# A change to a kernel

A Trainium2 kernel in raw Bass. Each change is traced through the code before it is run; then its result is given, and at the end why.

## The inputs

From the reference program:

~~~python
kernel_name = 'mk_conv_seq_d2_conv_nchw64_d1e6c0'
~~~

The reference program's inputs, by name, type and shape:

~~~text
x: float32 [16, 64, 128, 128]
L0_conv_lpf: float32 [7]
L1_conv_fg_w1: float32 [16, 64]
L1_conv_fg_w2: float32 [64, 16]
L1_conv_q_w: float32 [64, 64]
L1_conv_q_b: float32 [64]
L1_conv_sr1_w: float32 [64, 64, 8, 8]
L1_conv_sr1_b: float32 [64]
L1_conv_ln1_g: float32 [64]
L1_conv_ln1_b: float32 [64]
L1_conv_kv1_w: float32 [64, 128]
L1_conv_kv1_b: float32 [128]
L1_conv_sr2_w: float32 [64, 64, 16, 16]
L1_conv_sr2_b: float32 [64]
L1_conv_ln2_g: float32 [64]
L1_conv_ln2_b: float32 [64]
L1_conv_kv2_w: float32 [64, 128]
L1_conv_kv2_b: float32 [128]
L1_conv_dw_w: float32 [64, 1, 3, 3]
L1_conv_proj_w: float32 [64, 64]
L1_conv_proj_b: float32 [64]
~~~

## The kernel

This version passes the check below. Parts that the changes do not touch are left out, as marked.

~~~python
from contextlib import ExitStack
import numpy as np
import concourse.bass as bass
from concourse import mybir
F32 = mybir.dt.float32
BF16 = mybir.dt.bfloat16
ALU = mybir.AluOpType
ACT = mybir.ActivationFunctionType
AX = mybir.AxisListType
B, C, S = 16, 64, 128
NPIX = S * S
HALF = NPIX // 2
RANK = NPIX // 2
KH = 65
STEPS = 26
WAITS = 4
AHEAD = 2
WEIGHS = (2, 4, 7)
STAGES = {(0, 2): (1, 0, 6), (0, 6): (1, 1, 6), (1, 4): (1, 2, 6), (1, 9): (1, 3, 7),
          **{(8 * g - 12 + j, 9): (g, j, 7) for g in (2, 3) for j in range(4)}}
LOADS = {u: 2 if u == 2 else 4 * u - 8 for u in range(2, 8)}
NP = 3
CUTS = [HALF * i // NP for i in range(NP + 1)]
MIDS = [a + int(0.46 * (b - a)) for a, b in zip(CUTS, CUTS[1:])]
SIGNED = sum(b - m for m, b in zip(MIDS, CUTS[1:]))
FEWER = 2.0 * (RANK - SIGNED)
P = C // 2
MID = 5
BIG = 2.0 ** 100
SMALL = {}
# ... lines 31 to 39 left out
NSMALL = _off
SIGNALS = (
# ... lines 42 to 44 left out
    "av inv_ps rr xi_ps xf xt_ps xfd xfa "
    "q_ps qh qr qm ql c1_ps c2_ps kd ka kp kg "
    "mx_ps mx m8 lay_ps mr sc_ps ex va_ps vm vx pv_ps ou den_ps rc on ot_ps ox zb po_ps zo "
    "in_w1 in_xc0 in_xc1 in_w20 in_w21 in_w22 in_qs0 in_qs1 in_qs2 in_m0 in_m1 "
    "in_xh0 in_xh1 in_xh2 in_xh3 in_xh4 in_xh5 in_xh6 in_xh7 in_c stored"
).split()
def program(nc, xa, xb, lev, msel, xh, small, sr1w, sr2w, out, nb=B):
    ctx = ExitStack()
    with ctx:
        def sb(name, shape, dt=F32):
            return ctx.enter_context(nc.sbuf_tensor(name, shape, dt))
        cst = sb("cst", [128, NSMALL])
        R5 = sb("R5", [128, 2048])
# ... lines 58 to 60 left out
        Z = sb("Z", [128, C, S])
        R4 = sb("R4", [128, 8448])
        W = sb("Wk", [128, 3072])
        st = sb("st", [128, 88])
        sB = sb("sB", [128, C])
        ones = sb("ones", [64, 128])
        row = sb("row", [1, 128])
        selk = sb("selk", [64, 3, 4, 96], BF16)
        KST = sb("KST", [104, 4, 320], BF16)
        identb = sb("identb", [128, 128], BF16)
        pairb = sb("pairb", [128, 64], BF16)
        ps = ctx.enter_context(nc.psum_tensor("ps", [128, 8, 512], F32))
        def c(name, rows=128):
            o, w = SMALL[name]
            return cst[0:rows, o:o + w]
        xc = R6[:, :]
        junk = R5[:, 0:1024].bitcast(BF16)
        junka = R5[:, 1024:2048].bitcast(BF16)
        MF = [W[:, 256 * i:256 * i + 256].bitcast(BF16) for i in range(2)]
        TF = [W[:, 512 + 512 * i:1024 + 512 * i] for i in range(2)]
        dg = W[0:64, 2560:2624]
        XH = [(R4, R2)[k // 4][:, o:o + 1024].rearrange("p (c w) -> p c w", c=8)
              for k, o in enumerate([0, 1024, 2048, 3072, 4352, 5376, 6400, 7424])]
        SP = R1[:, 0:2 * C * KH].rearrange("p (c s k) -> p c s k", c=C, s=2)
        MAG = R4[:, 0:66 * C].rearrange("p (k c) -> p k c", c=C)
        GATE = R4[:, 66 * C:132 * C].rearrange("p (c k) -> p c k", c=C)
        MAGT = R2[:, 0:33 * 128]
        HID = R2[:, 33 * 128:33 * 128 + 1152]
        XF = R2[:, 0:S * C].rearrange("p (w c) -> p w c", c=C)
        XFT = R4[:, 0:64 * S].rearrange("p (v h) -> p v h", h=S)
        PB = R1[:, :].rearrange("p (b k n) -> p b k n", b=2, k=10)
        T1 = [R1[:, 532 * i:532 * i + 532].rearrange("p (h c n) -> p h c n", h=2, c=2) for i in range(2)]
        Y = [R1[:, 1064 + 1024 * i:2088 + 1024 * i].rearrange("p (j n) -> p j n", j=2) for i in range(2)]
        VT = [R1[:, 3112 + 512 * i:3624 + 512 * i] for i in range(2)]
        V = [R1[:, 4136 + 1024 * i:5160 + 1024 * i].rearrange("p (h g n) -> p h g n", h=2, g=4) for i in range(2)]
        XR = R4[:, 4224:4320].rearrange("p (g w) -> p g w", w=6)
        T1R = R4[0:96, 4320:4581]
        YR = R4[0:80, 4581:4842]
        RB = [R4[:, 4842 + 192 * i:5034 + 192 * i].rearrange("p (h g w) -> p h g w", h=2, w=6) for i in range(2)]
        T1M = [R4[:, 5226 + 80 * i:5306 + 80 * i].rearrange("p (g y) -> p g y", y=MID) for i in range(2)]
        YM = R4[:, 5386:5546].rearrange("p (j n) -> p j n", j=2)
        BD = R4[0:80, 5546:5626].rearrange("p (g y) -> p g y", y=MID)
        VM = R4[0:80, 5626:5754]
        ZM = [R4[0:96, 5754 + 128 * i:5882 + 128 * i] for i in range(2)]
        ZS = R1[:, 6184:8232].rearrange("p (g w) -> p g w", g=16)
        SQR = [W[:, 260 * i:260 * i + 260].rearrange("p (g k) -> p g k", g=4) for i in range(2)]
        SQI = [W[:, 520 + 260 * i:780 + 260 * i].rearrange("p (g k) -> p g k", g=4) for i in range(2)]
        S1 = [W[:, 1040 + 520 * i:1560 + 520 * i].rearrange("p (g h k) -> p g h k", g=4, h=2) for i in range(2)]
        GG = [W[:, 520 * i:520 * i + 520].rearrange("p (g s k) -> p g s k", g=4, s=2) for i in range(2)]
        RR = [W[:, 1040 + 512 * i:1552 + 512 * i] for i in range(2)]
        XS, XQ, XN, KK = (R2[0:64, 320 * i:320 * i + 320] for i in range(4))
        VS = R2[0:64, 1280:1664]
        KS = R2[0:64, 1664:2144].bitcast(BF16).rearrange("p (l k) -> p l k", l=3)
        VX = R2[:, 2944:3328].rearrange("p (b k) -> p b k", b=12)
        XP = R2[:, 2944:3264]
        VP1 = R2[0:64, 2144:2468].rearrange("p (a b) -> p a b", a=18)
        VP2 = R2[0:64, 2468:2568].rearrange("p (a b) -> p a b", a=10)
        QL = [R2[:, 3328:4352].bitcast(BF16), R2[:, 0:1024].bitcast(BF16)]
        TAP1 = R1[:, 0:2048].rearrange("p (t o) -> p t o", o=64)
        TAP2 = R1[:, 2048:10240].rearrange("p (t o) -> p t o", o=64)
        QH = [R5[:, 0:1024].bitcast(BF16), R4[:, 0:1024].bitcast(BF16)]
        QM = [R5[:, 1024:2048].bitcast(BF16), R4[:, 1024:2048].bitcast(BF16)]
        QS = [R6[0:104, 4096 * i:4096 * i + 4096].bitcast(BF16)
              .rearrange("p (h n) -> p h n", h=4) for i in range(2)]
        QS.append(R2[0:104, 4352:8448].bitcast(BF16).rearrange("p (h n) -> p h n", h=4))
        MX = [R2[:, 2576 + 16 * i:2592 + 16 * i].rearrange("p (a b) -> p a b", a=4) for i in range(2)]
        M8 = [R2[:, 2608 + 16 * i:2624 + 16 * i].bitcast(BF16).rearrange("p (a b c) -> p a b c", a=4, c=2)
              for i in range(2)]
        RD = [R2[:, 2640 + 16 * i:2656 + 16 * i] for i in range(2)]
        MR = [W[0:8, 2560 + 256 * i:2816 + 256 * i].bitcast(BF16) for i in range(2)]
        OR = [W[:, 512 * i:512 * i + 512] for i in range(2)]
        ON = W[:, 1024:1280]
        OX = W[:, 1280:1536]
        RS = [W[:, 1536 + 512 * i:2048 + 512 * i] for i in range(2)]
        (up_ps, t1, tm, yw_ps, yr, dn_ps, vt, tr_ps, vv, vr, z_ps, zz, xr, ru_ps, rt, rw_ps, ry, rd_ps, rb,
# ... lines 136 to 138 left out
         av, inv_ps, rr, xi_ps, xf, xt_ps, xfd, xfa,
         q_ps, qh, qr, qm, ql, c1_ps, c2_ps, kd, ka, kp, kg,
         mx_ps, mx, m8, lay_ps, mr, sc_ps, ex, va_ps, vm, vx, pv_ps, ou, den_ps, rc, on, ot_ps, ox, zb, po_ps, zo,
         in_w1, in_xc0, in_xc1, in_w20, in_w21, in_w22, in_qs0, in_qs1, in_qs2, in_m0, in_m1,
         *in_xh, in_c, stored) = signals = [ctx.enter_context(nc.semaphore(n)) for n in SIGNALS]
        zst = [zst0, zst1, zst2, zst3]
        in_xc, in_w2, in_qs, in_m = [in_xc0, in_xc1], [in_w20, in_w21, in_w22], [in_qs0, in_qs1, in_qs2], [in_m0, in_m1]
        ut = c("ut")
        NU = 8
        NT = 4 * NU
        o9, _ = SMALL["dw"]
        segs = ((0, 256, "1", VP1, 16), (256, 320, "2", VP2, 8))
        lo, cnt, gg, hi = st[:, 0:1], st[:, 80:88], st[:, 9:10], st[:, 11:12]
# ... lines 152 to 154 left out
        def P0(n, rows=128):
            return ps[0:rows, 7, 496:496 + n]
        class Bank7:
            def __init__(self):
                self.reader, self.asked = None, 0
            def free(self, e):
                if self.reader:
                    e.wait_ge(*self.reader)
            def ask(self):
                self.asked += 1
                self.reader = (md_g, self.asked)
        def pe_median(e, b7):
            for _ in range(2):
                yield
            e.wait_ge(md_v, 1)
            b7.free(e)
            e.matmul(P0(1), lhsT=c("swap"), rhs=pm[:, 0:1], start=True, stop=True).then_inc(md_p, 1)
# ... lines 172 to 178 left out
                e.matmul(P0(2 * NP), lhsT=c("pair"), rhs=cnt[:, 0:2 * NP], start=True, stop=False)
                e.matmul(P0(NP), lhsT=c("pair"), rhs=cnt[:, 0:NP], start=False, stop=True).then_inc(md_p, 1)
                b7.ask()
            for i in range(17):
                if i < 16:
                    e.wait_ge(md_ta, i + 1)
                    b7.free(e)
                    for q in range(4):
                        j = q % 2
                        op = e.matmul(ps[64 * j:64 * j + 64, 7, 336:464], lhsT=pairb[:, :], rhs=MF[i % 2][:, 128 * q:128 * q + 128],
                                      start=i == 0 and q < 2, stop=i == 15 and q > 1)
                    op.then_inc(md_fs, 1)
                yield
                if i > 0:
# ... lines 193 to 203 left out
            b7.free(e)
            e.matmul(P0(1, 64), lhsT=row[0:1, 0:64], rhs=ones[0:1, 0:1], start=True, stop=True).then_inc(md_p, 1)
            b7.ask()
            yield
# ... lines 208 to 225 left out
        def pool_median(e):
            for _ in range(2):
                yield
            for k in range(STEPS):
# ... lines 230 to 233 left out
                if k:
                    e.wait_ge(md_raise, k)
                e.tensor_scalar(lift, gg, FEWER, BIG, ALU.is_lt, ALU.mult).then_inc(md_lift, 1)
                e.wait_ge(md_lift, 2 * k + 1)
                e.tensor_tensor(lift, lift, mid, ALU.add).then_inc(md_lift, 1)
            for i in range(17):
                if i < 16:
                    e.wait_ge(md_ta, i + 1)
                    if i > 1:
                        e.wait_ge(md_mm, i - 1)
                    e.tensor_tensor(TF[i % 2], MF[i % 2], xc[:, 512 * i:512 * i + 512], ALU.add).then_inc(md_tb, 1)
                yield
                if i > 0:
                    yield
            yield
            yield
        def largest(e, k):
            e.tensor_reduce(m1[:, k:k + 1], xc[:, 2048 * k:2048 * k + 2048], axis=AX.X, op=ALU.max,
                            apply_absolute_value=True).then_inc(md_max, 1)
        def dve_median(e, before):
            for k in (2, 3):
                largest(e, k)
                yield
            e.wait_ge(md_max, before + 2)
            e.tensor_reduce(pm[:, 0:1], m1, axis=AX.X, op=ALU.max).then_inc(md_v, 1)
            e.memset(mids[:, 0:1], 0.0)
            e.wait_ge(md_p, 1)
            e.tensor_copy(other[:, 0:1], P0(1)).then_inc(md_g, 1)
            e.wait_ge(md_g, 1)
            e.tensor_tensor(hi, other[:, 0:1], pm[:, 0:1], ALU.max).then_inc(md_got, 1)
            e.wait_ge(md_got, 1)
            e.tensor_scalar(hs, c("halves"), hi, None, ALU.mult).then_inc(md_v, 1)
            for k in range(STEPS):
                mid, then = mids[:, k % 2:k % 2 + 1], mids[:, (k + 1) % 2:(k + 1) % 2 + 1]
                e.wait_ge(md_v, 2 + k)
                for i in range(NP):
                    o0, o1 = CUTS[i], MIDS[i]
# ... lines 271 to 274 left out
                    if i == 1 and k:
                        e.wait_ge(md_lift, 2 * k)
                        e.tensor_tensor(hi, hi, lift, ALU.min).then_inc(md_raise, 1)
                    yield
                e.wait_ge(md_p, 2 + k)
                e.tensor_reduce(gg, P0(2 * NP), axis=AX.X, op=ALU.add).then_inc(md_g, 1)
                if k < STEPS - 1:
                    e.wait_ge(md_g, 2 + k)
                    e.tensor_scalar(uu, gg, FEWER, hs[:, k + 1:k + 2], ALU.is_lt, ALU.mult).then_inc(md_got, 1)
                    e.wait_ge(md_got, 2 + k)
                    e.scalar_tensor_tensor(then, uu, hs[:, k + 2:k + 3], mid, ALU.subtract, ALU.add).then_inc(md_v, 1)
            e.wait_ge(md_lift, 2 * STEPS)
            e.tensor_tensor(hi, hi, lift, ALU.min).then_inc(md_v, 1)
            e.wait_ge(md_v, STEPS + 2)
            for i in range(17):
                if i < 16:
                    if i > 1:
                        e.wait_ge(md_tb, i - 1)
                        e.wait_ge(md_fs, i - 1)
                    e.tensor_scalar(MF[i % 2], xc[:, 512 * i:512 * i + 512], hi, BIG, ALU.is_le, ALU.mult).then_inc(md_ta, 1)
                yield
                if i > 0:
                    e.wait_ge(md_tb, i)
                    e.tensor_reduce(mm[:, i - 1:i], TF[(i - 1) % 2], axis=AX.X, op=ALU.min).then_inc(md_mm, 1)
                    yield
            e.wait_ge(md_fs, 16)
            e.tensor_reduce(cnt[:, 0:1], ps[:, 7, 336:464], axis=AX.X, op=ALU.add).then_inc(md_r, 1)
            e.wait_ge(md_mm, 16)
            e.tensor_reduce(pm[:, 0:1], mm, axis=AX.X, op=ALU.min).then_inc(md_row, 1)
            e.wait_ge(md_p, STEPS + 2)
            e.tensor_scalar(gg, P0(1), (RANK + 0.5) * BIG, None, ALU.is_ge).then_inc(md_g, 1)
            e.wait_ge(md_p, STEPS + 3)
            e.tensor_copy(row[:, :], ps[0:1, 7, 384:512]).then_inc(md_g, 1)
            e.wait_ge(md_g, STEPS + 3)
            e.tensor_tensor(row[:, 0:64], row[:, 0:64], row[:, 64:128], ALU.min).then_inc(md_row, 1)
            yield
            v2, q = st[0:64, 44:45], st[0:64, 45:46]
            e.wait_ge(md_p, STEPS + 4)
            e.tensor_tensor(v2, P0(1, 64), hi[0:64], ALU.subtract).then_inc(md_g, 1)
            e.tensor_scalar(gg[0:64], gg[0:64], -0.5, 0.5, ALU.mult, ALU.add).then_inc(md_got, 1)
            e.wait_ge(md_got, STEPS + 1)
            e.tensor_tensor(v2, v2, gg[0:64], ALU.mult).then_inc(md_got, 1)
# ... lines 317 to 325 left out
        def load_next(e, it, half):
            src = (xa, xb)[half][bass.ds(it, 1), :, :, :].rearrange("a c t n -> (a t) c n")
            for t in range(2):
                e.dma_start(xc[64 * t:64 * t + 64, 4096 * half:4096 * half + 4096], src[t, :, :]).then_inc(in_xc[half], 16)
        def load_image(e, it, k):
            xr_ = xh[bass.ds(it, 1), :, :].rearrange("a h n -> (a h) n")
            e.dma_start(XH[k].rearrange("p c w -> p (c w)"), xr_[:, 1024 * k:1024 * k + 1024]).then_inc(in_xh[k], 16)
        def add_median(e, k):
            e.tensor_tensor(XH[k], XH[k], sB[:, 8 * k:8 * k + 8].unsqueeze(2).to_broadcast([128, 8, 128]), ALU.add)
        def load_unit(e, u, a=0, b=24):
            g, par, k = u // 2, u % 2, u % 3
            e.wait_ge(ql, 4 * g + 4)
            if u >= 3:
                e.wait_ge(sc_ps, 40 * (u - 2))
            for n in range(a, b):
                r, h = n // 4, n % 4
                r0 = 64 * par + 16 * h
                e.dma_start(QS[k][16 * r:16 * r + 16, h, :],
                            (QH, QH, QH, QM, QM, QL)[r][g == 2][r0:r0 + 16, :]).then_inc(in_qs[k], 16)
        def loaded(u):
            return 16 * 24 * (u // 3 + 1)
        def free_levels(e, g):
            for u in {1: (0, 1), 3: (2, 3)}.get(g, ()):
                e.wait_ge(in_qs[u % 3], loaded(u))
        def tensor(e):
            b7 = Bank7()
            med = pe_median(e, b7)
            def slot(n):
                for _ in range(n):
                    next(med, None)
            def rest_up(b):
                e.wait_ge(xr, b + 1)
                b7.free(e)
                e.matmul(ps[0:96, 7, 0:261], lhsT=XR.rearrange("p g w -> p (g w)"), rhs=ut[:, 0:261],
                         start=True, stop=True).then_inc(ru_ps, 1)
                b7.reader = (rt, b + 1)
            def rest_across(b):
                b7.free(e)
                e.wait_ge(rt, b + 1)
                e.matmul(ps[0:80, 7, 0:261], lhsT=c("ur", 96), rhs=T1R, start=True, stop=True).then_inc(rw_ps, 1)
                b7.reader = (ry, b + 1)
            def rest_down(b):
                b7.free(e)
                e.wait_ge(ry, b + 1)
                for h in range(2):
                    op = e.matmul(ps[:, 7, 96 * h:96 * h + 96], lhsT=YR[:, 133 * h:133 * h + 128], rhs=c("dbd", 80),
                                  start=True, stop=True)
                op.then_inc(rd_ps, 1)
                b7.reader = (rb, b + 1)
            def mid_up(b):
                b7.free(e)
                e.wait_ge(tm, 8 * b + 8)
                for j in range(2):
                    op = e.matmul(ps[:, 7, 80 * j:80 * j + 80], lhsT=ut[:, 133 * j:133 * j + 128],
                                  rhs=T1M[b % 2].rearrange("p g y -> p (g y)"), start=True, stop=True)
                op.then_inc(mw_ps, 1)
                b7.reader = (my, b + 1)
            def mid_across(b):
                b7.free(e)
                e.wait_ge(my, b + 1)
                e.wait_ge(mb, b + 1)
                e.matmul(ps[0:80, 7, 0:128], lhsT=BD.rearrange("p g y -> p (g y)"), rhs=c("dxr", 80), start=True, stop=False)
                for j in range(2):
                    op = e.matmul(ps[0:80, 7, 64 * j:64 * j + 64], lhsT=YM[:, j, :], rhs=c(f"d{j}"), start=False, stop=j == 1)
                op.then_inc(mv_ps, 1)
                b7.reader = (mq, b + 1)
            def mid_down(b):
                b7.free(e)
                e.wait_ge(mq, b + 1)
                e.matmul(ps[0:96, 7, 0:128], lhsT=c("dbz", 80), rhs=VM, start=True, stop=True).then_inc(mz_ps, 1)
                b7.reader = (mzz, b + 1)
# ... lines 397 to 543 left out
                    else:
                        e.wait_ge(sig, 9)
                    e.matmul(ps[:, 2 + k, :], lhsT=c("edft"), rhs=RR[k], start=True, stop=True).then_inc(xi_ps, 1)
            e.wait_ge(xf, 16)
            for grp in range(16):
                k = grp % 4
                if grp > 3:
# ... lines 551 to 556 left out
                    op = e.transpose(ps[:, k, 128 * i:128 * i + 128], XF[:, 2 * v:2 * v + 2, :].rearrange("p w c -> p (w c)"),
                                     c("ident"))
                op.then_inc(xt_ps, 1)
                slot(1)
            b6, b7 = [(xfd, 8)], [(md_end, 1)]
            def stage(g, j, bk):
                v0 = 16 * g + 4 * j
                bank = b7 if bk == 7 else b6
                e.wait_ge(*bank[0])
                if g == 0:
                    e.wait_ge(xfa, 8)
                e.matmul(ps[:, bk, :], lhsT=c("qw"), rhs=XFT[:, v0:v0 + 4, :], start=True, stop=True).then_inc(q_ps, 1)
                bank[0] = (qr, 4 * g + j + 1)
            def conv2(part):
                for x in range(32 * part, 32 * part + 32):
                    i, j, r = x // 8, x % 8, 64 * (x % 2)
                    if x in (0, 33, 65):
                        e.wait_ge(in_w2[x // 32], 16)
                    op = e.matmul(ps[r:r + 64, 1, 0:64].rearrange("p (a b) -> p a b", a=8), lhsT=TAP2[:, x, :],
                                  rhs=XFT[:, j::8, i::16], start=x < 2, stop=x >= 126)
                    if x == 127:
                        op.then_inc(c2_ps, 1)
            stage(0, 0, 6)
            e.wait_ge(in_w1, 16)
            e.wait_ge(xfd, 8)
            e.wait_ge(xfa, 8)
            for n in range(32):
                i, j, r = n // 4, n % 4, 64 * (n % 2)
                op = e.matmul(ps[r:r + 64, 0, 0:256].rearrange("p (a b) -> p a b", a=16), lhsT=TAP1[:, n, :],
                              rhs=XFT[:, j::4, i::8], start=n < 2, stop=n >= 30)
            op.then_inc(c1_ps, 1)
            slot(4)
            for j in range(1, 4):
                stage(0, j, 6)
                conv2(j - 1)
                slot(4)
            conv2(3)
            for _ in med:
                pass
            e.wait_ge(kd, 2)
            e.wait_ge(ka, 1)
            e.matmul(ps[0:64, 2, 0:320], lhsT=c("pair")[:, 0:64], rhs=XP, start=True, stop=True).then_inc(kp, 1)
# ... lines 599 to 617 left out
            def maxima(u, s4, i):
                g, h0, blk_, bq = 32 * u + 8 * s4 + i, 2 * (i % 2), i // 2, i % 2
                if i == 0 and s4 == 0:
                    e.wait_ge(in_qs[u % 3], loaded(u))
                if g > 1:
                    e.wait_ge(mx, g - 1)
                for r in range(2):
                    q = QS[u % 3][0:96, h0 + r, 512 * s4 + 128 * blk_:512 * s4 + 128 * blk_ + 128]
                    op = e.matmul(ps[:, 2 + 2 * bq + r, 0:320], lhsT=q, rhs=KST[0:96, h0 + r, :], start=True, stop=True)
                op.then_inc(mx_ps, 1)
            def lay_max(t):
                pb = ps[:, 6, 0:256].bitcast(BF16)
                e.wait_ge(m8, 2 * t + 2)
                e.wait_ge(*b6[0])
                for i in range(4):
                    op = e.transpose(pb[0:8, 128 * i:128 * i + 128], M8[t % 2][:, i, :, :].rearrange("p a b -> p (a b)"),
                                     identb[:, :])
                op.then_inc(lay_ps, 1)
                b6[0] = (mr, t + 1)
# ... lines 637 to 652 left out
            def values():
                e.wait_ge(kg, 35)
                for i in range(3):
                    op = e.transpose(ps[:, 7, 64 * i:64 * i + 64], VS[:, 128 * i:128 * i + 128], c("ident", 64)[:, 0:64])
                op.then_inc(va_ps, 1)
                b7[0] = (vx, 1)
# ... lines 659 to 672 left out
            def denominators(t):
                e.wait_ge(ou, t + 1)
                e.wait_ge(*b6[0])
                for i in range(4):
                    op = e.transpose(ps[:, 6, 128 * i:128 * i + 128], OR[t % 2][:, 128 * i:128 * i + 128], c("ident"))
                op.then_inc(den_ps, 1)
                b6[0] = (on, t + 1)
            def turn_back(t):
                e.wait_ge(on, t + 1)
                e.wait_ge(*b6[0])
                for i in range(2):
                    op = e.transpose(ps[:, 6, 128 * i:128 * i + 128], ON[:, 128 * i:128 * i + 128], c("ident"))
                op.then_inc(ot_ps, 1)
                b6[0] = (ox, t + 1)
            def project_out(t):
                e.wait_ge(ox, t + 1)
                for i in range(2):
                    op = e.matmul(ps[:, 6, 128 * i:128 * i + 128], lhsT=OX[:, 128 * i:128 * i + 128], rhs=c("pw"),
                                  start=True, stop=True)
                op.then_inc(po_ps, 1)
                b6[0] = (zo, t + 1)
# ... lines 694 to 719 left out
        def vector(e):
            med = dve_median(e, 0)
            def slot(n):
                for _ in range(n):
                    next(med, None)
            for n in range(P + 5):
# ... lines 726 to 745 left out
                if 0 <= m < P and m % 2:
                    gq = m // 2
                    e.wait_ge(z_ps, gq + 1)
                    if gq == 0:
                        e.wait_ge(stored, 16)
                    e.tensor_copy(Z[:, 4 * gq:4 * gq + 4, :], ps[:, 6, :].rearrange("p (g w) -> p g w", g=4)).then_inc(zz, 1)
                m = n - 3
                if 0 <= m < P:
                    gq, o = m // 2, 2 * (m % 2)
                    e.wait_ge(tr_ps, m + 1)
                    if gq > 1:
                        e.wait_ge(z_ps, gq - 1)
                    e.tensor_copy(V[gq % 2][:, :, o:o + 2, :],
                                  ps[:, 5, :].rearrange("p (c h n) -> p h c n", c=2, h=2)).then_inc(vv, 1)
# ... lines 760 to 793 left out
            for n in range(18):
                if n < 16:
# ... lines 796 to 801 left out
                        e.wait_ge(inv_ps, n - 1)
                    e.tensor_tensor(GG[k], SP[:, s4, :, :], GATE[:, s4, 0:65].unsqueeze(2).to_broadcast([128, 4, 2, 65]),
                                    ALU.mult).then_inc(av, 1)
                m = n - 2
                if 0 <= m:
                    e.wait_ge(xi_ps, m + 1)
                    e.tensor_tensor(XF[:, :, 4 * m:4 * m + 4].rearrange("p w g -> p g w"),
                                    ps[:, 2 + m % 2, :].rearrange("p (g w) -> p g w", g=4), Z[:, 4 * m:4 * m + 4, :],
                                    ALU.add).then_inc(xf, 1)
            for grp in range(0, 16, 2):
                e.wait_ge(xt_ps, grp + 1)
                if grp == 0:
                    e.wait_ge(av, 16)
                e.tensor_copy(XFT[:, 4 * grp:4 * grp + 4, :],
                              ps[:, grp % 4, :].rearrange("p (v h) -> p v h", h=S)).then_inc(xfd, 1)
                slot(2)
            def stage(g, j, bk):
                o = 512 * j
                e.wait_ge(qh, 4 * g + j + 1)
                if 4 * g + j > 1:
                    e.wait_ge(ql, 4 * g + j - 1)
                e.scalar_tensor_tensor(RS[j % 2], ps[:, bk, :], c("qb"), QH[g == 2][:, o:o + 512],
                                       ALU.add, ALU.subtract).then_inc(qr, 1)
            for j in range(4):
                stage(0, j, 6)
                zj = Z[:, :, 32 * j:32 * j + 32]
                if j == 0:
                    e.wait_ge(xf, 16)
                e.tensor_tensor(zj, zj, c("pb").unsqueeze(2).to_broadcast([128, C, 32]), ALU.add).then_inc(zb, 1)
                slot(4)
            for _ in med:
                pass
            e.wait_ge(xt_ps, 16)
            e.memset(R2[0:64, 2144:2568], 0.0).then_inc(kd, 1)
            e.wait_ge(c2_ps, 1)
            e.tensor_copy(XP[:, 256:320], ps[:, 1, 0:64]).then_inc(kd, 1)
            e.wait_ge(kp, 1)
            e.tensor_scalar(XS[:, 0:256], ps[0:64, 2, 0:256], c("sr1b", 64), None, ALU.add)
            e.tensor_scalar(XS[:, 256:320], ps[0:64, 2, 256:320], c("sr2b", 64), None, ALU.add).then_inc(kd, 1)
            e.wait_ge(kp, 2)
            e.tensor_tensor(XS[:, :], XS[:, :], ps[0:64, 0, 0:320], ALU.subtract).then_inc(kd, 1)
            e.wait_ge(kd, 4)
            e.tensor_tensor(XQ[:, :], XS[:, :], XS[:, :], ALU.mult).then_inc(kd, 1)
            e.wait_ge(kp, 3)
            e.tensor_scalar(XQ[:, :], ps[0:64, 1, 0:320], 1e-5, None, ALU.add).then_inc(kd, 1)
            e.wait_ge(ka, 2)
            e.reciprocal(XQ[:, :], XQ[:, :]).then_inc(kd, 1)
            e.wait_ge(kd, 7)
            e.tensor_tensor(XN[:, :], XS[:, :], XQ[:, :], ALU.mult).then_inc(kd, 1)
            e.wait_ge(kd, 8)
            for s0, s1_, n, vp, w in segs:
# ... lines 853 to 866 left out
            def maxima(u, s4, i):
                g, h0, blk_, bq = 32 * u + 8 * s4 + i, 2 * (i % 2), i // 2, i % 2
                e.wait_ge(mx_ps, g + 1)
                e.tensor_reduce(MX[(4 * u + s4) % 2][:, blk_, h0:h0 + 2], ps[:, 2 + 2 * bq:4 + 2 * bq, 0:320],
                                axis=AX.X, op=ALU.max).then_inc(mx, 1)
            def split_max(t):
                k = t % 2
                e.wait_ge(mx, 8 * t + 8)
                if t > 1:
                    e.wait_ge(lay_ps, t - 1)
                e.tensor_copy(M8[k][:, :, :, 0], MX[k]).then_inc(m8, 1)
                e.wait_ge(m8, 2 * t + 1)
                e.tensor_tensor(M8[k][:, :, :, 1], MX[k], M8[k][:, :, :, 0], ALU.subtract).then_inc(m8, 1)
# ... lines 880 to 895 left out
            def denominators(t):
                heads = ps[:, 6, :].rearrange("p (a d) -> p a d", a=16)
                e.wait_ge(den_ps, t + 1)
                e.reciprocal(RD[t % 2], heads[:, :, 16]).then_inc(rc, 1)
                if t:
                    e.wait_ge(ot_ps, t)
                e.wait_ge(rc, t + 1)
                e.tensor_tensor(ON.rearrange("p (a d) -> p a d", a=16), heads[:, :, 0:16],
                                RD[t % 2].unsqueeze(2).to_broadcast([128, 16, 16]), ALU.mult).then_inc(on, 1)
            def project_out(t):
                u, s4 = t // 4, t % 4
                w0 = 2 * (16 * (u // 2) + 4 * s4) + u % 2
                zo_ = Z[:, :, w0:w0 + 7:2]
                e.wait_ge(po_ps, t + 1)
                if t == 0:
                    e.wait_ge(zb, 4)
                e.tensor_tensor(zo_, ps[:, 6, 0:256].rearrange("p (w c) -> p c w", w=4), zo_, ALU.add).then_inc(zo, 1)
# ... lines 913 to 937 left out
            def slot(n):
                for _ in range(n):
                    next(med, None)
# ... lines 941 to 1018 left out
            def stage(g, j, bk):
                o = 512 * j
                e.wait_ge(q_ps, 4 * g + j + 1)
                if j == 0:
                    free_levels(e, g)
                e.activation(QH[g == 2][:, o:o + 512], ps[:, bk, :], ACT.Identity, bias=c("qb")).then_inc(qh, 1)
# ... lines 1025 to 1039 left out
            def lay_max(t):
                pb = ps[:, 6, 0:256].bitcast(BF16)
                e.wait_ge(lay_ps, t + 1)
                if t > 1:
                    e.wait_ge(in_m[t % 2], 16 * (t // 2))
                e.activation(MR[t % 2], pb[0:8, :], ACT.Copy).then_inc(mr, 1)
# ... lines 1046 to 1070 left out
        def gpsimd(e):
            med = pool_median(e)
            def slot(n):
                for _ in range(n):
                    next(med, None)
            def gather(b):
                if b:
                    e.wait_ge(ru_ps, b)
                for i in range(2):
                    op = e.tensor_copy(XR[:, 8 * i:8 * i + 8, :], XH[2 * b + i][:, :, 61:67])
                op.then_inc(xr, 1)
            gather(0)
            e.memset(ZS, 0.0).then_inc(zcl, 1)
            for n in range(P + 5):
# ... lines 1085 to 1108 left out
                if n >= 12 and n % 8 > 3:
# ... lines 1110 to 1112 left out
                    for q in range(i, i + 1 if b < 3 else 4):
                        rows = Z[:, 16 * b + 4 * q:16 * b + 4 * q + 4, :]
                        e.tensor_tensor(rows, rows, ZS[:, 4 * q:4 * q + 4, :], ALU.add).then_inc(zad, 1)
                slot(1 if n >= P or n % 4 == 0 and n > 8 else 0)
            for n in range(17):
                slot(1)
                m = n - 1
                if m >= 0:
                    k = m % 2
                    e.wait_ge(im, m + 1)
                    e.tensor_tensor(SQI[k], SP[:, 4 * m:4 * m + 4, 1, :], SP[:, 4 * m:4 * m + 4, 1, :], ALU.mult).then_inc(sqi, 1)
                    e.wait_ge(sqi, m + 1)
                    e.wait_ge(sq, m + 1)
                    e.tensor_tensor(MAG[:, 0:65, 4 * m:4 * m + 4].rearrange("p k g -> p g k"), SQR[k], SQI[k],
                                    ALU.add).then_inc(mag, 1)
            slot(18)
            slot(16)
            def stage(g, j, bk):
                o = 512 * j
                mid, low = QM[g == 2][:, o:o + 512], QL[g == 2][:, o:o + 512]
                e.wait_ge(qr, 4 * g + j + 1)
                if j == 0:
                    free_levels(e, g)
                e.tensor_copy(mid, RS[j % 2]).then_inc(qm, 1)
                e.wait_ge(qm, 4 * g + j + 1)
                e.tensor_tensor(low, RS[j % 2], mid, ALU.subtract).then_inc(ql, 1)
            for j in range(4):
                stage(0, j, 6)
                slot(4)
            for _ in med:
                pass
            steps = 0
            e.wait_ge(ka, 4)
            for i, (s0, s1_, n, vp, w) in enumerate(segs):
                dst = (VS[:, 0:256] if n == "1" else VS[:, 256:320]).rearrange("p (a b) -> p a b", a=w)
                for t9 in range(9):
                    dx, dy = t9 // 3, t9 % 3
                    sc = cst[0:64, o9 + 3 * dy + dx:o9 + 3 * dy + dx + 1]
                    part = (XS, XN)[t9 % 2][:, 0:w * w].rearrange("p (a b) -> p a b", a=w) if t9 else dst
                    e.tensor_scalar(part, vp[:, dx:dx + w, dy:dy + w], sc, None, ALU.mult).then_inc(kg, 1)
                    steps += 1
                    if t9:
                        e.wait_ge(kg, steps)
                        e.tensor_tensor(dst, dst, part, ALU.add).then_inc(kg, 1)
                        steps += 1
                        if t9 < 8:
# ... lines 1159 to 1161 left out
            for t in range(NT + 2):
                u, s4 = t // 4, t % 4
                live, prev = t < NT, 0 <= t - 1 < NT
                for w in range(10):
                    if (t, w) in STAGES:
                        stage(*STAGES[t, w])
                    if w == 9 and live and u == 7:
                        for k in (2 * s4, 2 * s4 + 1):
                            e.wait_ge(in_xh[k], 16)
                            add_median(e, k)
        def sync(e, it):
            for b in range(4):
                e.wait_ge(zad, 4 * b) if b else e.wait_ge(zcl, 1)
                e.wait_ge(mzz, b + 1)
                for z in range(6):
                    e.dma_start(ZS[61 + z:62 + z, :, :], ZM[b % 2][16 * z:16 * z + 16, :]).then_inc(zst[b], 16)
            e.wait_ge(av, 8)
            e.dma_start(TAP1[:, :, :], sr1w).then_inc(in_w1, 16)
            e.dma_start(TAP2[:, 0:33, :], sr2w[:, 0:33, :]).then_inc(in_w2[0], 16)
            e.wait_ge(av, 16)
            e.dma_start(TAP2[:, 33:65, :], sr2w[:, 33:65, :]).then_inc(in_w2[1], 16)
            e.wait_ge(md_v, STEPS + 2)
            e.dma_start(TAP2[:, 65:128, :], sr2w[:, 65:128, :]).then_inc(in_w2[2], 16)
            e.wait_ge(md_end, 1)
            load_unit(e, 0)
            load_unit(e, 1)
            def lay_max(t):
                u, s4 = t // 4, t % 4
                e.wait_ge(mr, t + 1)
                if u >= 3:
                    e.wait_ge(sc_ps, 40 * (u - 2))
                e.dma_start(QS[u % 3][96:104, :, 512 * s4:512 * s4 + 512],
                            MR[t % 2].unsqueeze(1).to_broadcast([8, 4, 512])).then_inc(in_m[t % 2], 16)
            for t in range(AHEAD):
                lay_max(t)
            for t in range(NT):
                u, s4 = t // 4, t % 4
                if t and t + AHEAD - 1 < NT:
                    lay_max(t + AHEAD - 1)
                if u == 6:
                    if s4 == 0:
                        e.wait_ge(q_ps, 16)
                        e.wait_ge(ql, 16)
                        e.wait_ge(sc_ps, 240)
                    for k in (2 * s4, 2 * s4 + 1):
                        load_image(e, it, k)
                if u == 7 and s4 == 0:
                    e.wait_ge(sc_ps, 280)
                    load_next(e, it, 0)
                for v, t0 in LOADS.items():
                    if t0 <= t < t0 + 4:
                        load_unit(e, v, 6 * (t - t0), 6 * (t - t0) + 6)
            e.wait_ge(sc_ps, 320)
            load_next(e, it, 1)
            for half in range(2):
                e.wait_ge(in_xc[half], 32)
            e.wait_ge(zo, NT)
            e.sem_clear(stored)
            e.dma_start(out[bass.ds(it, 1), :, :].rearrange("a h n -> (a h) n"),
                        Z[:, :, :].rearrange("p c w -> p (c w)")).then_inc(stored, 16)
        def first_tensor(e):
            e.wait_ge(in_c, 16)
            e.wait_ge(vm, 1)
            for _ in pe_median(e, Bank7()):
                pass
        def first_vector(e):
            e.wait_ge(in_w1, 16)
            e.tensor_copy(selk[:, :, :, :].rearrange("p a b c -> p (a b c)"), R2[0:64, 0:1152])
            e.wait_ge(in_w2[0], 16)
            e.tensor_copy(KST[96:104, :, :].rearrange("p a b -> p (a b)"), R2[96:104, 2000:3280])
            e.wait_ge(in_c, 16)
            e.tensor_copy(identb[:, :], c("ident"))
            e.tensor_copy(pairb[:, :], c("pair")[:, 0:64])
            e.memset(ones[:, :], 1.0).then_inc(vm, 1)
            e.memset(st[:, 60:61], 0.0).then_inc(stored, 16)
            for half in range(2):
                e.wait_ge(in_xc[half], 32)
            for k in range(2):
                largest(e, k)
            for _ in dve_median(e, 2):
                pass
        def first_scalar(e):
            e.wait_ge(in_xc[0], 32)
            e.wait_ge(in_xc[1], 32)
            for _ in act_median(e):
                pass
        def first_gpsimd(e):
            e.wait_ge(in_xc[0], 32)
            e.wait_ge(in_xc[1], 32)
            for _ in pool_median(e):
                pass
            e.wait_ge(md_end, 1)
            for k in range(8):
                e.wait_ge(in_xh[k], 16)
                add_median(e, k)
        def first_sync(e):
            e.dma_start(cst[:, :], small).then_inc(in_c, 16)
            e.dma_start(R2[0:64, 0:1152], lev).then_inc(in_w1, 16)
            e.dma_start(R2[96:104, 2000:3280], msel).then_inc(in_w2[0], 16)
            load_next(e, B - 2, 0)
# ... lines 1262 to 1267 left out
                load_next(e, B - 1, half)
            for half in range(2):
                e.wait_ge(in_xc[half], 32)
        cleared = range(signals[0].num, stored.num)
        with nc.Block() as blk:
            blk.sync(first_sync)
            blk.gpsimd(first_gpsimd)
# ... lines 1275 to 1285 left out
                blk.tensor(tensor)
            nc.sync.sem_clear(cleared)
            nc.all_engine_barrier()
        nc.sync.wait_ge(stored, 16)
def host_layout(inp):
    g = {k[8:] if k.startswith("L") else k: np.asarray(v) for k, v in inp.items()}
    sm = np.zeros((128, NSMALL), np.float32)
    def put(name, a, r0=0):
        o, w = SMALL[name]
        sm[r0:r0 + a.shape[0], o:o + a.shape[1]] = a
# ... lines 1296 to 1304 left out
    half = 2 * np.pi * np.outer(n + 0.5, np.arange(65)) / 128
# ... lines 1306 to 1308 left out
    put("halves", np.tile(2.0 ** (1 - np.arange(STEPS + 1)), (128, 1)))
# ... lines 1310 to 1346 left out
    put("qb", np.tile(g["q_b"], 2).reshape(128, 1))
# ... lines 1348 to 1354 left out
    put("pb", np.tile(g["proj_b"], (128, 1)))
    def taps(w, k):
        return np.ascontiguousarray(w.reshape(64, 64, k, k // 2, 2).transpose(4, 1, 2, 3, 0).reshape(128, k * k // 2, 64))
# ... lines 1358 to 1369 left out
def kernel(**inputs):
    import concourse.bacc as _bacc
    from concourse.bass_utils import run_bass_kernel_spmd as _run
    nc = _bacc.Bacc("TRN2", target_bir_lowering=False, num_devices=1)
    arrays = host_layout(inputs)
    args = [nc.dram_tensor(k, a.shape, F32, kind="ExternalInput").ap() for k, a in arrays.items()]
    args.append(nc.dram_tensor("out_dram", (B, S, C * S), F32, kind="ExternalOutput").ap())
    program(nc, *args)
    r = _run(nc, [arrays], core_ids=[0])
    return np.ascontiguousarray(r.results[0]["out_dram"].reshape(B, S, C, S).transpose(0, 2, 1, 3))
~~~

## The check

Each version is built for the chip and then run in the instruction-level simulator with its race detector on. The run must end, and the outputs must be finite and agree with the reference within bounds. A version can fail by a data race, a semaphore race, a deadlock, NaN or inf, wrong values, a read of memory that it has not written, or a refusal by the build. The simulator fills memory that was never written with NaN and refuses most reads of bytes that still belong to an earlier tile.

## Change 1, to the kernel above

~~~diff
--- before.py
+++ after.py
@@ -45,8 +45,8 @@
     "av inv_ps rr xi_ps xf xt_ps xfd xfa "
     "q_ps qh qr qm ql c1_ps c2_ps kd ka kp kg "
     "mx_ps mx m8 lay_ps mr sc_ps ex va_ps vm vx pv_ps ou den_ps rc on ot_ps ox zb po_ps zo "
-    "in_w1 in_xc0 in_xc1 in_w20 in_w21 in_w22 in_qs0 in_qs1 in_qs2 in_m0 in_m1 "
-    "in_xh0 in_xh1 in_xh2 in_xh3 in_xh4 in_xh5 in_xh6 in_xh7 in_c stored"
+    "in_w1 in_xc0 in_w20 in_w21 in_w22 in_qs0 in_qs1 in_qs2 in_m0 in_m1 "
+    "in_xh0 in_xh1 in_xh2 in_xh3 in_xh4 in_xh5 in_xh6 in_xh7 in_c stored in_xc1"
 ).split()
 def program(nc, xa, xb, lev, msel, xh, small, sr1w, sr2w, out, nb=B):
     ctx = ExitStack()
@@ -76,8 +76,8 @@
         xc = R6[:, :]
         junk = R5[:, 0:1024].bitcast(BF16)
         junka = R5[:, 1024:2048].bitcast(BF16)
-        MF = [W[:, 256 * i:256 * i + 256].bitcast(BF16) for i in range(2)]
-        TF = [W[:, 512 + 512 * i:1024 + 512 * i] for i in range(2)]
+        MF = [R5[:, 256 * i:256 * i + 256].bitcast(BF16) for i in range(3)]
+        TF = [R5[:, 768 + 512 * i:1280 + 512 * i] for i in range(2)]
         dg = W[0:64, 2560:2624]
         XH = [(R4, R2)[k // 4][:, o:o + 1024].rearrange("p (c w) -> p c w", c=8)
               for k, o in enumerate([0, 1024, 2048, 3072, 4352, 5376, 6400, 7424])]
@@ -139,8 +139,8 @@
          av, inv_ps, rr, xi_ps, xf, xt_ps, xfd, xfa,
          q_ps, qh, qr, qm, ql, c1_ps, c2_ps, kd, ka, kp, kg,
          mx_ps, mx, m8, lay_ps, mr, sc_ps, ex, va_ps, vm, vx, pv_ps, ou, den_ps, rc, on, ot_ps, ox, zb, po_ps, zo,
-         in_w1, in_xc0, in_xc1, in_w20, in_w21, in_w22, in_qs0, in_qs1, in_qs2, in_m0, in_m1,
-         *in_xh, in_c, stored) = signals = [ctx.enter_context(nc.semaphore(n)) for n in SIGNALS]
+         in_w1, in_xc0, in_w20, in_w21, in_w22, in_qs0, in_qs1, in_qs2, in_m0, in_m1,
+         *in_xh, in_c, stored, in_xc1) = signals = [ctx.enter_context(nc.semaphore(n)) for n in SIGNALS]
         zst = [zst0, zst1, zst2, zst3]
         in_xc, in_w2, in_qs, in_m = [in_xc0, in_xc1], [in_w20, in_w21, in_w22], [in_qs0, in_qs1, in_qs2], [in_m0, in_m1]
         ut = c("ut")
@@ -179,13 +179,15 @@
                 e.matmul(P0(2 * NP), lhsT=c("pair"), rhs=cnt[:, 0:2 * NP], start=True, stop=False)
                 e.matmul(P0(NP), lhsT=c("pair"), rhs=cnt[:, 0:NP], start=False, stop=True).then_inc(md_p, 1)
                 b7.ask()
+            for _ in range(2):
+                yield
             for i in range(17):
                 if i < 16:
                     e.wait_ge(md_ta, i + 1)
                     b7.free(e)
                     for q in range(4):
                         j = q % 2
-                        op = e.matmul(ps[64 * j:64 * j + 64, 7, 336:464], lhsT=pairb[:, :], rhs=MF[i % 2][:, 128 * q:128 * q + 128],
+                        op = e.matmul(ps[64 * j:64 * j + 64, 7, 336:464], lhsT=pairb[:, :], rhs=MF[i % 3][:, 128 * q:128 * q + 128],
                                       start=i == 0 and q < 2, stop=i == 15 and q > 1)
                     op.then_inc(md_fs, 1)
                 yield
@@ -241,7 +243,7 @@
                     e.wait_ge(md_ta, i + 1)
                     if i > 1:
                         e.wait_ge(md_mm, i - 1)
-                    e.tensor_tensor(TF[i % 2], MF[i % 2], xc[:, 512 * i:512 * i + 512], ALU.add).then_inc(md_tb, 1)
+                    e.tensor_tensor(TF[i % 2], MF[i % 3], xc[:, 512 * i:512 * i + 512], ALU.add).then_inc(md_tb, 1)
                 yield
                 if i > 0:
                     yield
@@ -252,6 +254,8 @@
                             apply_absolute_value=True).then_inc(md_max, 1)
         def dve_median(e, before):
             for k in (2, 3):
+                if k == 2 and before == 0:
+                    e.wait_ge(in_xc[1], 32)
                 largest(e, k)
                 yield
             e.wait_ge(md_max, before + 2)
@@ -288,10 +292,10 @@
             e.wait_ge(md_v, STEPS + 2)
             for i in range(17):
                 if i < 16:
-                    if i > 1:
-                        e.wait_ge(md_tb, i - 1)
-                        e.wait_ge(md_fs, i - 1)
-                    e.tensor_scalar(MF[i % 2], xc[:, 512 * i:512 * i + 512], hi, BIG, ALU.is_le, ALU.mult).then_inc(md_ta, 1)
+                    if i > 2:
+                        e.wait_ge(md_tb, i - 2)
+                        e.wait_ge(md_fs, i - 2)
+                    e.tensor_scalar(MF[i % 3], xc[:, 512 * i:512 * i + 512], hi, BIG, ALU.is_le, ALU.mult).then_inc(md_ta, 1)
                 yield
                 if i > 0:
                     e.wait_ge(md_tb, i)
@@ -544,6 +548,7 @@
                     else:
                         e.wait_ge(sig, 9)
                     e.matmul(ps[:, 2 + k, :], lhsT=c("edft"), rhs=RR[k], start=True, stop=True).then_inc(xi_ps, 1)
+                slot(2 if n < 17 else 1)
             e.wait_ge(xf, 16)
             for grp in range(16):
                 k = grp % 4
@@ -557,7 +562,6 @@
                     op = e.transpose(ps[:, k, 128 * i:128 * i + 128], XF[:, 2 * v:2 * v + 2, :].rearrange("p w c -> p (w c)"),
                                      c("ident"))
                 op.then_inc(xt_ps, 1)
-                slot(1)
             b6, b7 = [(xfd, 8)], [(md_end, 1)]
             def stage(g, j, bk):
                 v0 = 16 * g + 4 * j
@@ -584,15 +588,14 @@
                 i, j, r = n // 4, n % 4, 64 * (n % 2)
                 op = e.matmul(ps[r:r + 64, 0, 0:256].rearrange("p (a b) -> p a b", a=16), lhsT=TAP1[:, n, :],
                               rhs=XFT[:, j::4, i::8], start=n < 2, stop=n >= 30)
+                slot(1 if n in (2, 5, 8) else 0)
             op.then_inc(c1_ps, 1)
-            slot(4)
+            for _ in med:
+                pass
             for j in range(1, 4):
                 stage(0, j, 6)
                 conv2(j - 1)
-                slot(4)
             conv2(3)
-            for _ in med:
-                pass
             e.wait_ge(kd, 2)
             e.wait_ge(ka, 1)
             e.matmul(ps[0:64, 2, 0:320], lhsT=c("pair")[:, 0:64], rhs=XP, start=True, stop=True).then_inc(kp, 1)
@@ -746,8 +749,8 @@
                 if 0 <= m < P and m % 2:
                     gq = m // 2
                     e.wait_ge(z_ps, gq + 1)
-                    if gq == 0:
-                        e.wait_ge(stored, 16)
+                    if gq % 4 == 0:
+                        e.wait_ge(stored, 4 * gq + 16)
                     e.tensor_copy(Z[:, 4 * gq:4 * gq + 4, :], ps[:, 6, :].rearrange("p (g w) -> p g w", g=4)).then_inc(zz, 1)
                 m = n - 3
                 if 0 <= m < P:
@@ -802,19 +805,22 @@
                         e.wait_ge(inv_ps, n - 1)
                     e.tensor_tensor(GG[k], SP[:, s4, :, :], GATE[:, s4, 0:65].unsqueeze(2).to_broadcast([128, 4, 2, 65]),
                                     ALU.mult).then_inc(av, 1)
+                slot(1 if n < 17 else 0)
                 m = n - 2
                 if 0 <= m:
                     e.wait_ge(xi_ps, m + 1)
                     e.tensor_tensor(XF[:, :, 4 * m:4 * m + 4].rearrange("p w g -> p g w"),
                                     ps[:, 2 + m % 2, :].rearrange("p (g w) -> p g w", g=4), Z[:, 4 * m:4 * m + 4, :],
                                     ALU.add).then_inc(xf, 1)
+                slot(1 if n < 16 else 0)
             for grp in range(0, 16, 2):
                 e.wait_ge(xt_ps, grp + 1)
                 if grp == 0:
                     e.wait_ge(av, 16)
                 e.tensor_copy(XFT[:, 4 * grp:4 * grp + 4, :],
                               ps[:, grp % 4, :].rearrange("p (v h) -> p v h", h=S)).then_inc(xfd, 1)
-                slot(2)
+            for _ in med:
+                pass
             def stage(g, j, bk):
                 o = 512 * j
                 e.wait_ge(qh, 4 * g + j + 1)
@@ -828,9 +834,6 @@
                 if j == 0:
                     e.wait_ge(xf, 16)
                 e.tensor_tensor(zj, zj, c("pb").unsqueeze(2).to_broadcast([128, C, 32]), ALU.add).then_inc(zb, 1)
-                slot(4)
-            for _ in med:
-                pass
             e.wait_ge(xt_ps, 16)
             e.memset(R2[0:64, 2144:2568], 0.0).then_inc(kd, 1)
             e.wait_ge(c2_ps, 1)
@@ -1126,7 +1129,8 @@
                     e.tensor_tensor(MAG[:, 0:65, 4 * m:4 * m + 4].rearrange("p k g -> p g k"), SQR[k], SQI[k],
                                     ALU.add).then_inc(mag, 1)
             slot(18)
-            slot(16)
+            for _ in med:
+                pass
             def stage(g, j, bk):
                 o = 512 * j
                 mid, low = QM[g == 2][:, o:o + 512], QL[g == 2][:, o:o + 512]
@@ -1138,9 +1142,6 @@
                 e.tensor_tensor(low, RS[j % 2], mid, ALU.subtract).then_inc(ql, 1)
             for j in range(4):
                 stage(0, j, 6)
-                slot(4)
-            for _ in med:
-                pass
             steps = 0
             e.wait_ge(ka, 4)
             for i, (s0, s1_, n, vp, w) in enumerate(segs):
@@ -1169,7 +1170,13 @@
                         for k in (2 * s4, 2 * s4 + 1):
                             e.wait_ge(in_xh[k], 16)
                             add_median(e, k)
+        def store(e, row, q):
+            e.dma_start(out[row, :, 2048 * q:2048 * q + 2048].rearrange("a h n -> (a h) n"),
+                        Z[:, 16 * q:16 * q + 16, :].rearrange("p c w -> p (c w)")).then_inc(stored, 16)
         def sync(e, it):
+            for q in range(4):
+                e.wait_ge(yr, 2 * q + 2)
+                store(e, bass.ds(it, 1), q)
             for b in range(4):
                 e.wait_ge(zad, 4 * b) if b else e.wait_ge(zcl, 1)
                 e.wait_ge(mzz, b + 1)
@@ -1180,7 +1187,6 @@
             e.dma_start(TAP2[:, 0:33, :], sr2w[:, 0:33, :]).then_inc(in_w2[0], 16)
             e.wait_ge(av, 16)
             e.dma_start(TAP2[:, 33:65, :], sr2w[:, 33:65, :]).then_inc(in_w2[1], 16)
-            e.wait_ge(md_v, STEPS + 2)
             e.dma_start(TAP2[:, 65:128, :], sr2w[:, 65:128, :]).then_inc(in_w2[2], 16)
             e.wait_ge(md_end, 1)
             load_unit(e, 0)
@@ -1211,14 +1217,11 @@
                 for v, t0 in LOADS.items():
                     if t0 <= t < t0 + 4:
                         load_unit(e, v, 6 * (t - t0), 6 * (t - t0) + 6)
+            e.sem_clear(in_xc[1])
             e.wait_ge(sc_ps, 320)
             load_next(e, it, 1)
-            for half in range(2):
-                e.wait_ge(in_xc[half], 32)
+            e.wait_ge(in_xc[0], 32)
             e.wait_ge(zo, NT)
-            e.sem_clear(stored)
-            e.dma_start(out[bass.ds(it, 1), :, :].rearrange("a h n -> (a h) n"),
-                        Z[:, :, :].rearrange("p c w -> p (c w)")).then_inc(stored, 16)
         def first_tensor(e):
             e.wait_ge(in_c, 16)
             e.wait_ge(vm, 1)
@@ -1233,7 +1236,7 @@
             e.tensor_copy(identb[:, :], c("ident"))
             e.tensor_copy(pairb[:, :], c("pair")[:, 0:64])
             e.memset(ones[:, :], 1.0).then_inc(vm, 1)
-            e.memset(st[:, 60:61], 0.0).then_inc(stored, 16)
+            e.memset(Z[:, :, :], 0.0)
             for half in range(2):
                 e.wait_ge(in_xc[half], 32)
             for k in range(2):
@@ -1268,7 +1271,7 @@
                 load_next(e, B - 1, half)
             for half in range(2):
                 e.wait_ge(in_xc[half], 32)
-        cleared = range(signals[0].num, stored.num)
+        cleared = range(signals[0].num, in_xc1.num)
         with nc.Block() as blk:
             blk.sync(first_sync)
             blk.gpsimd(first_gpsimd)
@@ -1286,7 +1289,9 @@
                 blk.tensor(tensor)
             nc.sync.sem_clear(cleared)
             nc.all_engine_barrier()
-        nc.sync.wait_ge(stored, 16)
+        for q in range(4):
+            store(nc.sync, slice(0, 1), q)
+        nc.sync.wait_ge(stored, 64)
 def host_layout(inp):
     g = {k[8:] if k.startswith("L") else k: np.asarray(v) for k, v in inp.items()}
     sm = np.zeros((128, NSMALL), np.float32)
@@ -1376,4 +1381,4 @@
     args.append(nc.dram_tensor("out_dram", (B, S, C * S), F32, kind="ExternalOutput").ap())
     program(nc, *args)
     r = _run(nc, [arrays], core_ids=[0])
-    return np.ascontiguousarray(r.results[0]["out_dram"].reshape(B, S, C, S).transpose(0, 2, 1, 3))
+    return np.ascontiguousarray(np.roll(r.results[0]["out_dram"], -1, 0).reshape(B, S, C, S).transpose(0, 2, 1, 3))
~~~

### Trace

1. The hunks in order.
 - `SIGNALS` and its unpacking move `in_xc1` behind `stored`.
 - `MF` goes from two slots in W to three in R5[0:768]. `TF` goes to R5[768:1792].
 - `pe_median` gets two bare yields and `MF[i % 3]`. `pool_median` indexes `i % 3`.
 - `dve_median` waits for `in_xc[1]` when `before == 0`. Its slot waits become `i - 2`.
 - In `tensor`, slots move into the inverse-transform loop and the first convolution, and the drain comes earlier.
 - In `vector`, the wait on `stored` becomes four waits, and slots move into the GG loop. `gpsimd` drains before its stages.
 - `store` is new: four quarter stores at the start of `sync`, on one semaphore. The last TAP2 load loses its `md_v` wait.
 - `sem_clear(in_xc[1])` is added, and the end store goes. `first_vector` memsets Z. `cleared` now ends before `in_xc1`. Four stores follow the loop, and `np.roll` reorders the rows.

2. Semaphore lists. Both the string and the tuple end `*in_xh, in_c, stored, in_xc1`, so names and handles match. `range(signals[0].num, in_xc1.num)` now clears `stored` each trip and keeps `in_xc1`.

3. MF slots. Write i=3 reuses slot 0 and waits `md_tb` 1 and `md_fs` 1, which are the readers of i=0. Write i=15 waits 13, the readers of i=12. Slot distance and counts agree.

4. R5 sharing. `junk` covers R5[0:1024] and `junka` R5[1024:2048]. Could Pool's TF[0] at 768:1280 hit a live `junka` write? Pool waits `md_ta` 1. Vector issues that after `md_v` 28, behind `md_lift` 52, behind the last `md_g`, behind `md_p` 27, the matmul over all counts. The Activation engine's wait chain sits partly in lines left out, but `cnt` feeds that matmul.

5. QH[0] at R5[0:1024]. `stage(0, 0, 6)` lets the Activation engine write R5[0:256], which is MF[0]. Is i=15 finished there? `tensor` reaches the stage after `xfd` 8. Vector's new slots number 17 + 16 = 33. The mask loop has 1 + 2*16 = 33 yields. If the hidden earlier slots consume exactly 2 + 78 yields, vector has waited `md_tb` 16 and read TF before any `xfd`. TensorE's reads come earlier on its own queue: 17*2 + 1 = 35 slots are 2 bare yields plus 33. The counts fit, with the earlier slot total unseen.

6. Interleaving and deadlock, on that alignment. Vector at n=0 issues masks 1 and 2, and its first slot needs `md_p` 27. TensorE gives that at its own n=0 slot. At n=1, TensorE needs `md_ta` 1 and 2, both issued. At n=8, vector issues mask 10 (i=9), which waits `md_fs` 7; TensorE gave 7 at its n=6. The last reduce, mm16, falls at n=16. No cycle appears. Pool drains while vector advances, its `md_mm` waits lagging by two masks.

7. TAP2[:, 65:128] is R1[6208:10240]. The SP readers of R1[0:8320] finish by `av` 16, and that wait stays ahead of the load. The lost `md_v` wait guarded nothing printed in those bytes.

8. `in_xc1`. After the first block it should stand at 32, though part of `first_sync` is left out. Vector's wait for 32 in iteration 0 is then met. `sync` clears only after `sc_ps` 280, far behind vector's wait through the median and `md_end`. The new load waits `sc_ps` 320, so the QS readers are done. The next vector wait covers `largest` k=2 and 3, the first printed readers of columns 4096 and up. The printed users of that half follow it through `md_v` or `md_ta`.

9. Values. Iteration `it` stores the result of it-1 into row `it`. Iteration 0 stores the Z memset into row 0, which the stores after the loop replace with result 15. `np.roll(..., -1, 0)` then puts raw row i+1 at i and raw row 0 at 15. That is right. The two writes of row 0 are separated by vector's wait for 64 and the barriers.

10. `stored`. `sync` runs `e.wait_ge(yr, 2 * q + 2)` then `store(...)` for q = 0..3, each `.then_inc(stored, 16)`. Vector runs `if gq % 4 == 0: e.wait_ge(stored, 4 * gq + 16)`, so it waits 16, 32, 48 and 64 before overwriting Z[0:16], Z[16:32], Z[32:48] and Z[48:64]. Totals match, and 64 is safe because it needs all four. Is 16 safe for quarter 0?

11. Can store 1 be in flight when vector waits for 16? Its only gate is `yr` 4. `yr` belongs to the stage after `yw_ps`, ahead of `dn_ps`, `tr_ps` and `z_ps`. Vector's wait for gq=0 sits in the branch for m=1, placed above `m = n - 3` and so deeper in the pipeline, n about 5 or 6. The `yr` of pair 3 belongs near n=4. It needs a free Y slot, hence an early `dn_ps`, and nothing from `zz` 1. So no printed wait puts store 1 behind the completion of store 0, and `sync` never waits on `stored` between stores. Each store moves 128 * 2048 * 4 bytes = 1 MiB, several microseconds, so overlap is easy.

12. What does 16 mean with two stores in flight? The Trainium skill's page "DMA: Bandwidth & Descriptors" says a DMA's 16 increments come from engines that finish independently. It says two DMAs in flight on one semaphore can satisfy a lower multiple of 16 before the earlier one has finished, and it asks for one semaphore per in-flight transfer. Here some of store 0's increments plus some of store 1's reach 16, and vector may overwrite Z rows that store 0 still reads. Thresholds 32 and 48 have the same form. Placing both on the sync queue does not repair this, since the same page denies completion order per issuing engine.

13. The code's other intermediate waits are built differently: `in_xh` has eight semaphores, `in_w2` three, `zst` four, `in_m` alternates. The waits on `in_qs` take whole units' counts, and a later unit's loads on the same semaphore are issued only behind `e.wait_ge(sc_ps, 40 * (u - 2))`; the waits on the pairs sharing `in_xc[half]` take full totals. The four stores after the loop wait only for 64 and are sound.

14. Weighing. Buffer moves, slot counts, the row rotation and the late wait on `in_xc1` all hold as far as printed. What remains is `stored` at 16, 32 and 48, each reachable by increments of different outstanding DMAs. It arises in the first loop iteration, at vector's gq=0 wait. The expected failure is a semaphore race. The doubt is whether the detector treats stores on one queue as completing in order, in which case the version would run through.

Verdict before the run: it fails with a semaphore race (chance of passing: 35 in 100).

### Result

The version failed with a semaphore race.

~~~text
SemaphoreRace: DVE (I-3962) waits for semaphore $222 stored >= 16, which can be met by SP (I-1267) (incremented it to 16) and also by SP (I-1273) (incremented it to 32): on hardware the wait may pass after either.
~~~

## Why change 1 failed

Another version passed the same check. Against the failing version:

~~~diff
--- before.py
+++ after.py
@@ -46,7 +46,7 @@
     "q_ps qh qr qm ql c1_ps c2_ps kd ka kp kg "
     "mx_ps mx m8 lay_ps mr sc_ps ex va_ps vm vx pv_ps ou den_ps rc on ot_ps ox zb po_ps zo "
     "in_w1 in_xc0 in_w20 in_w21 in_w22 in_qs0 in_qs1 in_qs2 in_m0 in_m1 "
-    "in_xh0 in_xh1 in_xh2 in_xh3 in_xh4 in_xh5 in_xh6 in_xh7 in_c stored in_xc1"
+    "in_xh0 in_xh1 in_xh2 in_xh3 in_xh4 in_xh5 in_xh6 in_xh7 in_c stored0 stored1 stored2 stored3 in_xc1"
 ).split()
 def program(nc, xa, xb, lev, msel, xh, small, sr1w, sr2w, out, nb=B):
     ctx = ExitStack()
@@ -140,7 +140,8 @@
          q_ps, qh, qr, qm, ql, c1_ps, c2_ps, kd, ka, kp, kg,
          mx_ps, mx, m8, lay_ps, mr, sc_ps, ex, va_ps, vm, vx, pv_ps, ou, den_ps, rc, on, ot_ps, ox, zb, po_ps, zo,
          in_w1, in_xc0, in_w20, in_w21, in_w22, in_qs0, in_qs1, in_qs2, in_m0, in_m1,
-         *in_xh, in_c, stored, in_xc1) = signals = [ctx.enter_context(nc.semaphore(n)) for n in SIGNALS]
+         *in_xh, in_c, stored0, stored1, stored2, stored3, in_xc1) = signals = [ctx.enter_context(nc.semaphore(n)) for n in SIGNALS]
+        stored = [stored0, stored1, stored2, stored3]
         zst = [zst0, zst1, zst2, zst3]
         in_xc, in_w2, in_qs, in_m = [in_xc0, in_xc1], [in_w20, in_w21, in_w22], [in_qs0, in_qs1, in_qs2], [in_m0, in_m1]
         ut = c("ut")
@@ -750,7 +751,7 @@
                     gq = m // 2
                     e.wait_ge(z_ps, gq + 1)
                     if gq % 4 == 0:
-                        e.wait_ge(stored, 4 * gq + 16)
+                        e.wait_ge(stored[gq // 4], 16)
                     e.tensor_copy(Z[:, 4 * gq:4 * gq + 4, :], ps[:, 6, :].rearrange("p (g w) -> p g w", g=4)).then_inc(zz, 1)
                 m = n - 3
                 if 0 <= m < P:
@@ -1172,7 +1173,7 @@
                             add_median(e, k)
         def store(e, row, q):
             e.dma_start(out[row, :, 2048 * q:2048 * q + 2048].rearrange("a h n -> (a h) n"),
-                        Z[:, 16 * q:16 * q + 16, :].rearrange("p c w -> p (c w)")).then_inc(stored, 16)
+                        Z[:, 16 * q:16 * q + 16, :].rearrange("p c w -> p (c w)")).then_inc(stored[q], 16)
         def sync(e, it):
             for q in range(4):
                 e.wait_ge(yr, 2 * q + 2)
@@ -1291,7 +1292,8 @@
             nc.all_engine_barrier()
         for q in range(4):
             store(nc.sync, slice(0, 1), q)
-        nc.sync.wait_ge(stored, 64)
+        for q in range(4):
+            nc.sync.wait_ge(stored[q], 16)
 def host_layout(inp):
     g = {k[8:] if k.startswith("L") else k: np.asarray(v) for k, v in inp.items()}
     sm = np.zeros((128, NSMALL), np.float32)
~~~

`store` issues each quarter of Z with `.then_inc(stored, 16)`. `sync` issues four of them, gated only by `e.wait_ge(yr, 2 * q + 2)`, and never waits on `stored` in between. Vector runs `if gq % 4 == 0: e.wait_ge(stored, 4 * gq + 16)`, that is 16, 32, 48 and 64. When it waits for 16, the second store may already be in flight, so part of each store's increments can add up to 16. The message says this: `stored >= 16` can be met by I-1267 (to 16) or I-1273 (to 32), likely the stores q=0 and q=1. The thresholds 32 and 48 have the same form (not run). 64 needs all four.

The repair gives each quarter its own semaphore: `.then_inc(stored[q], 16)`, `e.wait_ge(stored[gq // 4], 16)`, the four names in `SIGNALS` and the unpacking, and four final waits. That cures the fault, since 16 on `stored[q]` can come only from that quarter's store.

The rule stands in the message and in the Trainium skill's page "DMA: Bandwidth & Descriptors": engines of one DMA finish independently, and two DMAs in flight must not share a semaphore for an intermediate wait. The result could be wrong on a chip too: vector's `tensor_copy` into `Z[:, 4 * gq:4 * gq + 4, :]` may overwrite rows that the store still reads.

The trace in hindsight. The forecast was right. Steps 10 to 12 decided it: thresholds 16, 32, 48, 64 on one semaphore, no wait between the stores, and increments from independent engines.

Recounting: 17 + 16 = 33 vector slots, 1 + 2*16 = 33 mask yields, 2 + 33 = 35 TensorE slots, and 1 MiB per store hold.

Steps 4, 5, 6 and 8 rested partly on left-out lines of the medians and `first_sync`. Step 11 placed the `yr` of pair 3 near n=4 without printed lines; the message confirms only that both stores can meet the wait. Step 14's doubt whether the checker takes one queue's stores as ordered is settled: it does not order them across DMA engines. The repair leaves the R5 moves, slot counts, row rotation and `in_xc1` as they were, and it passed.

To carry over. When one DMA is split into several with a waiter for each part, check whether a later part can be issued before the waiter's threshold is met; if so, a shared semaphore is not sound for that threshold, and unless each waiter takes the total, the parts need semaphores of their own or a wait between them.
